# A change to a kernel

A Trainium2 kernel in raw Bass. Each change is traced through the code before it is run; then its result is given, and at the end why.

## The inputs

From the reference program:

~~~python
kernel_name = 'mk_prb_d1_jaxref_r2_d10c29'
_drawn_inputs = setup_inputs
def setup_inputs(seed: int=0):
    np.random.seed(seed)
    _w = jnp.asarray
    def _L0_attn_setup():
        import jax, jax.numpy as jnp
        import numpy as np
        B, S, D, H = (4, 1024, 512, 16)
        HD = D // H
        key = jax.random.key(seed)
        ks = jax.random.split(key, 5)
        s = 1.0 / np.sqrt(D)
        return {'x': jax.random.normal(ks[0], (B, S, D), dtype=jnp.float32), 'W_attn': jax.random.normal(ks[1], (D, 3 * D), dtype=jnp.float32) * s, 'b_attn': jnp.zeros((3 * D,), dtype=jnp.float32), 'W_proj': jax.random.normal(ks[2], (D, D), dtype=jnp.float32) * s, 'b_proj': jnp.zeros((D,), dtype=jnp.float32)}
    _L0_attn_in = _L0_attn_setup()
    def _L0_ffn_setup():
        import jax, jax.numpy as jnp
        import numpy as np
        BLOCK = 16
        _GRID = jnp.array([0.0, 0.5, 1.0, 1.5, 2.0, 3.0, 4.0, 6.0], dtype=jnp.float32)
        _MID = jnp.array([0.25, 0.75, 1.25, 1.75, 2.5, 3.5, 5.0], dtype=jnp.float32)
        def fp4_quant_dequant(x):
            shape = x.shape
            xb = x.reshape(shape[:-1] + (shape[-1] // BLOCK, BLOCK))
            scale = jnp.max(jnp.abs(xb), axis=-1, keepdims=True) / 6.0
            scale = jnp.maximum(scale, jnp.float32(1e-12))
            xn = xb / scale
            idx = jnp.searchsorted(_MID, jnp.abs(xn))
            q = _GRID[idx] * jnp.sign(xn) * scale
            return q.reshape(shape)
        def fp4_linear(x, w):
            xq = fp4_quant_dequant(x)
            wq = fp4_quant_dequant(w)
            return jnp.einsum('bsk,nk->bsn', xq, wq)
        key = jax.random.key(seed)
        k1, k2, k3, k4 = jax.random.split(key, 4)
        H, I = (512, 1408)
        x = jax.random.normal(k1, (4, 2048, H), dtype=jnp.float32)
        w_gate = jax.random.normal(k2, (I, H), dtype=jnp.float32) * 0.02
        w_up = jax.random.normal(k3, (I, H), dtype=jnp.float32) * 0.02
        w_down = jax.random.normal(k4, (H, I), dtype=jnp.float32) * 0.02
        return {'x': x, 'w_gate': w_gate, 'w_up': w_up, 'w_down': w_down}
    _L0_ffn_in = _L0_ffn_setup()
    _d = {'L0_attn_x': _L0_attn_in['x'], 'L0_attn_W_attn': _L0_attn_in['W_attn'], 'L0_attn_b_attn': _L0_attn_in['b_attn'], 'L0_attn_W_proj': _L0_attn_in['W_proj'], 'L0_attn_b_proj': _L0_attn_in['b_proj'], 'L0_ffn_w_gate': _L0_ffn_in['w_gate'], 'L0_ffn_w_up': _L0_ffn_in['w_up'], 'L0_ffn_w_down': _L0_ffn_in['w_down']}
    _x0 = _d['L0_attn_x']
    _d['L0_attn_x'] = jax.random.normal(jax.random.fold_in(jax.random.key(seed), 1), (8, 1024, 512), dtype=_x0.dtype)
    del _x0
    return _d
def setup_inputs(seed=0):
    import zlib
    import numpy as np
    out = dict(_drawn_inputs(seed))
    spreads = {'L0_attn_b_attn': (0.0, 0.1), 'L0_attn_b_proj': (0.0, 0.1)}
    factors = {}
    for name, (base, spread) in spreads.items():
        noise = np.random.default_rng([zlib.crc32(name.encode()), seed]).standard_normal(out[name].shape)
        drawn = base * np.exp(spread * noise) if base else spread * noise
        out[name] = jnp.asarray(drawn.astype(out[name].dtype))
    for name, factor in factors.items():
        out[name] = (out[name] * factor).astype(out[name].dtype)
    return out
~~~

## The kernel

This version passes the check below. Parts that the changes do not touch are left out, as marked.

~~~python
from contextlib import ExitStack
import concourse.bass as bass
from concourse import mybir
P = 128
ALU = mybir.AluOpType
ACT = mybir.ActivationFunctionType
AX = mybir.AxisListType
F32 = mybir.dt.float32
F32R = mybir.dt.float32r
BF16 = mybir.dt.bfloat16
HEADS = 16
EPS = 1e-5
MASKED = -1e30
BLK = 16
ROUND = float(2 ** 22)
TIE = 1.0 - 2.0 ** -24
MIN_SCALE = 1e-12
def attention(nc, x, w_attn, b_attn, w_proj, b_proj, qk_scratch, ones_scratch, inv_scratch, acc, norm_stats):
    B, S, D = x.shape
    HD = D // HEADS
    KC = D // P
    ST = S // P
    HG = P // HD
    G = HEADS // HG
    PAIRS = HEADS // 2
    HP = 2 * HD
    QC = 512
    NQ = S // QC
    PER = QC // P
    NQK = 2 * G * NQ
    SCALE = float(HD) ** -0.5
    KS = 3 * HD
    KM = KS + 2
    UNITS = [(c, kt, max(0, kt * P - c * QC)) for c in reversed(range(NQ)) for kt in range((c + 1) * PER)]
    NU = len(UNITS)
    ENDS = [i + 1 for i, (c, kt, _) in enumerate(UNITS) if kt == (c + 1) * PER - 1]
    ST_RING, PT_RING, SLOTS, XR = 3, 3, 4, 4
    TILES = 2 * ST
    TILE = [(h, q) for h in range(2) for t in range(ST // 2) for q in (ST - 1 - t, t)]
    SHARE = [2 if off == 0 else 1 if off < QC - P else 0 for _, _, off in UNITS]
    M_UNIT = ENDS[0] - 1
    EARLY = sum(SHARE[M_UNIT + 1:])
    INV_UNIT = 3
    assert sum(SHARE) == TILES and SHARE[M_UNIT] == 0
    def beside(p, u):
        first = TILES + EARLY + p * TILES + sum(SHARE[:u])
        return [divmod(n, TILES) for n in range(first, first + SHARE[u]) if n < PAIRS * TILES]
    AHEAD = 2 * NQ
    QK = [(g, r, c) for c in range(NQ) for g in range(AHEAD // 2) for r in range(2)]
    QK += [(g, r, c) for g in range(AHEAD // 2, G) for r in range(2) for c in range(NQ)]
    GROUP0 = max(i for i, (g, _, _) in enumerate(QK) if g == 0) + 1
    OUT = [*range(ST // 2, ST), *range(ST // 2)]
    PROJ = """QK0 QK1 QK2 T4 QK3 T5 V0 T6 V1 T7 V2 QK4 QK5 V3 QK6 V4 QK7 V5
              QK8 QK9 QK10 QK11 QK12 QK13 QK14 QK15 V6 V7""".split()
    PROJ = [(use.rstrip("0123456789"), int(use.lstrip("TQKV"))) for use in PROJ]
    DENSE = PROJ + [("N", t) for t in range(XR)] + [("P", k) for k in range(ST)]
    DN = {use: i for i, use in enumerate(DENSE)}
    ND = len(DENSE)
    assert NQ == 2 and XR == PER and AHEAD == ST - XR and len(QK) == NQK and len(PROJ) == NQK + ST + ST - XR
    assert ND % 2 == 0 and XR % 2 == 0 and (PAIRS * NU * 2) % ST_RING == 0 and (PAIRS * NU) % PT_RING == 0
    with ExitStack() as ctx:
        def sb(name, shape, dt=F32):
            return ctx.enter_context(nc.sbuf_tensor(name, shape, dt))
        def sem(name):
            return ctx.enter_context(nc.semaphore(name))
        wa = sb("wa", [P, 2, KC, 3 * D], F32R)
        wp = sb("wp", [P, KC, D])
# ... lines 68 to 70 left out
        xs = sb("xs", [P, XR, D])
        st6 = sb("st6", [P, 2, 6])
        mv = sb("mv", [P, ST, 2])
        arena = sb("arena", [P, 2, KC, S], F32R)
# ... lines 75 to 80 left out
        yt = sb("yt", [P, G, S])
        ysum = sb("ysum", [P, NQ, QC])
# ... lines 83 to 85 left out
        ob = sb("ob", [P, 2, D])
        ident = sb("ident", [P, P])
# ... lines 88 to 92 left out
        ps_dense = ctx.enter_context(nc.psum_tensor("ps_dense", [P, 2, 512], F32))
        ps_s = ctx.enter_context(nc.psum_tensor("ps_s", [P, S], F32))
        ps_st = ctx.enter_context(nc.psum_tensor("ps_st", [P, ST_RING, 512], F32))
        ps_y = ctx.enter_context(nc.psum_tensor("ps_y", [P, QC], F32))
# ... lines 97 to 102 left out
        x_in = [sem(f"a_x_in{i}") for i in range(XR)]
        bn_part = sem("a_bn_part")
        bn_tile = sem("a_bn_tile")
        var_eps = sem("a_var_eps")
        rstd = sem("a_rstd")
        normed = sem("a_normed")
        kept = sem("a_kept")
        d_full = sem("a_d_full")
        t_hi, t_lo = sem("a_t_hi"), sem("a_t_lo")
        qk_hi, qk_lo = sem("a_qk_hi"), sem("a_qk_lo")
        qk_out = [sem(f"a_qk_out{i}") for i in range(2)]
        v_done = sem("a_v_done")
# ... lines 115 to 121 left out
        st_exp = sem("a_st_exp")
        pv_done = sem("a_pv_done")
        y_copy = sem("a_y_copy")
# ... lines 125 to 128 left out
        last_inverted = sem("a_last_inverted")
        last_in = [sem(f"a_last_in{n}") for n in range(NQ)]
        y_div = sem("a_y_div")
        res_in = [sem(f"a_res_in{i}") for i in range(2)]
        o_res = sem("a_o_res")
        o_sum = sem("a_o_sum")
        o_out = [sem(f"a_o_out{i}") for i in range(2)]
        ONE = 1
        LOOPED = [*x_in, bn_part, bn_tile, var_eps, rstd, normed, kept, d_full, t_hi, t_lo, qk_hi, qk_lo, *qk_out,
                  v_done, *stack_in, s_full, s_max, m_full, m_hi, m_lo, m_in, st_full, st_exp, pv_done, y_copy, den_in, inverted,
                  last_inverted, *last_in, inv_out, inv_in, y_div, *res_in, o_res, o_sum, *o_out]
        DMA = 16
        LOADS = 7
        LOADS_AFTER = {6: 4, 7: 3, 9: 1, 11: 1, 12: 1, 13: 1, 14: 1}
        flat_pt = pt[:, :, :, :].rearrange("p r h n -> p (r h n)")
        def w_stage(k):
            return flat_pt[:, (k % 2) * 3 * D:(k % 2 + 1) * 3 * D]
        def stack(p):
            s = p % SLOTS
            return stack01[:, s] if s < 2 else arena[:, s - 2]
        def bank(kind, i):
            return ps_dense[:, DN[kind, i] % 2]
        def v_ones(t, p, h):
            first = (t * PAIRS + p) * 3 * HD + h * HP
            return v[:, first:first + HP]
        def y_rows(p, h):
            first = (p + h) % 2 * HP
            return (first, first + HD, first) if h == 0 else (first, first, first + HD)
        def over_heads():
            return stage[:, 0].rearrange("p a n -> p (a n)")
        def scores_bank(p, n):
            return ps_s[:, :] if p == 0 or n % 2 == 0 else ps_dense[:, 0]
        def y_bank(n):
            return ps_dense[:, 1] if n == 0 else ps_y[:, :]
        def filled(eng, b, kind, i, final=False):
            eng.wait_ge(d_full, b * ND + (ONE + XR + DN[kind, i] + 1 - (XR if final else 0)))
        X_BANK = [t % 2 if t < XR else DN["T", t] % 2 for t in range(ST)]
        HALVES = [(use, half) for use in PROJ for half in (0, 1)][-3 - TILES:-3]
        FIRST = {half: n for n, half in enumerate(HALVES)}
        NEEDS = {("QK", i): (c + 1) * PER for i, (_, _, c) in enumerate(QK)}
        NEEDS.update({("V", t): t + 1 for t in range(ST)})
        def batches(eng, body):
            with eng.Fori(0, B - 1) as b:
                body(b, False)
            body(B - 1, True)
        block = ctx.enter_context(nc.Block())
        @block.sync
        def _(sp):
# ... lines 177 to 180 left out
            rows = w_proj.rearrange("(k p) n -> p k n", p=P)
            sp.dma_start(wp[HD:P], rows[0:P - HD]).then_inc(b_load, DMA)
            sp.dma_start(wp[0:HD], rows[P - HD:P]).then_inc(b_load, DMA)
            sp.dma_start(bqk[:, :], b_attn[0:2 * D].rearrange("(g p) -> p g", p=P),
                         allow_slow_non_contiguous=True).then_inc(b_load, DMA)
# ... lines 186 to 192 left out
            def load_x(b, t):
                sp.wait_ge(t_hi, ONE + b * ST + max(t - XR + 1, 0))
                sp.dma_start(xs[:, t % XR], x[b, t * P:(t + 1) * P, :]).then_inc(x_in[t % XR], DMA)
# ... lines 196 to 200 left out
                def stack_loads(p):
                    g, o = p * 2 // HG, p * 2 % HG * HD
                    loads = [(stack(p)[j * HD:(j + 1) * HD, 2 * r:2 * r + 2],
                              qk_scratch[r, part, g, o:o + HP].rearrange("(h d) n -> d h n", h=2))
                             for r, parts in ((0, (0, 1, 0)), (1, (0, 0, 1))) for j, part in enumerate(parts)]
                    loads.append((stack(p)[KS:KM, 2:4], ones_scratch.unsqueeze(1).to_broadcast([2, 2, S])))
                    return [(p, *load) for load in loads]
                def load(p, dst, src):
                    sp.dma_start(dst.bitcast(F32), src).then_inc(stack_in[p % SLOTS], DMA)
                def maxima(p):
                    sp.wait_ge(m_lo, ONE + b * PAIRS + p + 1)
                    for j in range(2):
                        sp.dma_start(stack(p)[KS + j:KS + j + 1, 0:2].rearrange("o h (t n) -> o h t n", t=ST).bitcast(F32),
                                     mr[:, j].bitcast(F32)).then_inc(m_in, DMA)
# ... lines 215 to 238 left out
                def invert(p):
                    sp.wait_ge(y_copy, ONE + b * PAIRS * NQ + (p + 1) * NQ)
                    for h in range(2):
                        for n in range(NQ):
                            first = (h * S + UNITS[ENDS[n] - 1][0] * QC) // den.shape[1]
                            sp.dma_start(den[first:first + QC // den.shape[1], :],
                                         ysum[y_rows(p, h)[2]:y_rows(p, h)[2] + 1, n].rearrange("o (a k) -> o a k", k=den.shape[1]))\
                              .then_inc(den_in, DMA)
                    sp.wait_ge(inverted, ONE + b * (PAIRS - 1) + p + 1)
                    sp.dma_start(inv_scratch.rearrange("h (a k) -> (h a) k", k=den.shape[1]), inv[:, :]).then_inc(inv_out, DMA)
                    sp.wait_ge(inv_out, ONE + b * (PAIRS - 1) * DMA + (p + 1) * DMA)
                    for h in range(2):
                        sp.dma_start(over_heads()[y_rows(p, h)[1]:y_rows(p, h)[1] + HD].bitcast(F32),
                                     inv_scratch[h:h + 1, :].to_broadcast([HD, S])).then_inc(inv_in, DMA)
# ... lines 253 to 273 left out
        def _(pool):
# ... lines 275 to 289 left out
            def inv_std(b, t):
                pool.wait_ge(bn_tile, ONE + b * ST + t + 1)
                nc.gpsimd.tensor_tensor(mv[:, t, 1:2], mv[:, t, 1:2], eps[:, :], ALU.add).then_inc(var_eps, 1)
                pool.wait_ge(var_eps, ONE + b * ST + t + 1)
                nc.gpsimd.tensor_tensor(mv[:, t, 1:2], mv[:, t, 1:2], mhalf[:, :], ALU.pow).then_inc(rstd, 1)
            for t in range(XR):
                inv_std(0, t)
            def body(b, final):
                for t in range(XR, ST):
                    inv_std(b, t)
                def x_and_bias(t):
                    pool.wait_ge(res_in[t % 2], ONE + b * (ST // 2) * DMA + (t // 2 + 1) * DMA)
                    nc.gpsimd.tensor_tensor(res[:, t % 2], res[:, t % 2], bp[:, :], ALU.add).then_inc(o_res, 1)
                for t in range(2):
                    x_and_bias(t)
                pool.wait_ge(o_res, ONE + b * ST + 2)
                for p in range(PAIRS):
                    for n in range(NQ):
                        c = UNITS[ENDS[n] - 1][0]
                        cols = slice(c * QC, (c + 1) * QC)
                        if p == PAIRS - 1:
                            pool.wait_ge(last_in[n], ONE + b * 2 * DMA + 2 * DMA)
                        elif n == 0:
                            pool.wait_ge(inv_in, ONE + b * (PAIRS - 1) * 2 * DMA + (p + 1) * 2 * DMA)
                        for h in range(2):
                            rows = slice(y_rows(p, h)[1], y_rows(p, h)[1] + HD)
                            nc.gpsimd.tensor_tensor(yt[rows, p * 2 // HG, cols], ysum[rows, n],
                                                    over_heads()[rows, cols].bitcast(F32), ALU.mult).then_inc(y_div, 1)
                    if p == PAIRS - 3 and not final:
                        pool.wait_ge(y_div, ONE + b * PAIRS * NQ * 2 + (p + 1) * NQ * 2)
                        for t in range(XR):
                            inv_std(b + 1, t)
                        pool.wait_ge(rstd, ONE + (b + 1) * ST + XR)
                pool.wait_ge(y_div, ONE + b * PAIRS * NQ * 2 + PAIRS * NQ * 2)
                for t in range(2, ST):
                    x_and_bias(t)
            batches(pool, body)
        @block.vector
        def _(dve):
# ... lines 329 to 333 left out
            def stats(b, t):
                dve.wait_ge(x_in[t % XR], ONE + b * (ST // XR) * DMA + (t // XR + 1) * DMA)
                nc.vector.bn_stats(st6[:, t % 2], xs[:, t % XR]).then_inc(bn_part, 1)
                if t == 0:
                    dve.wait_ge(kept, ONE + b)
                dve.wait_ge(bn_part, ONE + b * ST + t + 1)
                nc.vector.memset(carrier[:, :], 0.0)
                nc.vector.bn_aggr(mv[:, t], st6[:, t % 2]).then_inc(bn_tile, 1)
            def norm(b, t):
                dve.wait_ge(rstd, ONE + b * ST + t + 1)
                nc.vector.tensor_scalar(xs[:, t % XR], xs[:, t % XR], mv[:, t, 0:1], mv[:, t, 1:2],
                                        ALU.subtract, ALU.mult).then_inc(normed, 1)
            def low_of_x(b, t):
                dve.wait_ge(t_hi, ONE + b * ST + t + 1)
                cols = slice(t * P, (t + 1) * P)
                nc.vector.tensor_tensor(arena[:, 1, :, cols], ps_dense[:, X_BANK[t]].rearrange("p (k n) -> p k n", k=KC),
                                        arena[:, 0, :, cols].bitcast(F32), ALU.subtract).then_inc(t_lo, 1)
            for t in range(XR):
                stats(0, t)
# ... lines 353 to 356 left out
            def body(b, final):
                def row_max(p, n):
                    h, q = TILE[n]
                    dve.wait_ge(s_full, ONE + b * PAIRS * TILES + p * TILES + n + 1)
                    nc.vector.tensor_reduce(mx[:, h * ST + q:h * ST + q + 1], scores_bank(p, n)[:, 0:(q + 1) * P], axis=AX.X,
                                            op=ALU.max, negate=True).then_inc(s_max, 1)
                def split_max(p):
                    dve.wait_ge(m_full, ONE + b * PAIRS + p + 1)
                    dve.wait_ge(m_in, ONE + b * PAIRS * 2 * DMA + p * 2 * DMA)
                    nc.vector.tensor_copy(mr[:, 0], ps_s[0:TILES, 0:P]).then_inc(m_hi, 1)
                    dve.wait_ge(m_hi, ONE + b * PAIRS + p + 1)
                    nc.vector.tensor_tensor(mr[:, 1], ps_s[0:TILES, 0:P], mr[:, 0].bitcast(F32),
                                            ALU.subtract).then_inc(m_lo, 1)
                def leave(p, n):
                    dve.wait_ge(y_div, ONE + b * PAIRS * NQ * 2 + max((p - 1) * NQ * 2 + (n + 1) * 2, 0))
                    dve.wait_ge(pv_done, ONE + b * PAIRS * NU + p * NU + ENDS[n])
                    nc.vector.tensor_copy(ysum[:, n], y_bank(n)).then_inc(y_copy, 1)
                def invert_last(n):
                    dve.wait_ge(o_out[n], ONE + b * (ST // 2) * DMA)
                    dve.wait_ge(y_copy, ONE + b * PAIRS * NQ + (PAIRS - 1) * NQ + n + 1)
                    nc.vector.reciprocal(ob[:, n], ysum[:, n]).then_inc(last_inverted, 1)
                def invert(p):
                    dve.wait_ge(den_in, ONE + b * (PAIRS - 1) * 2 * NQ * DMA + (p + 1) * 2 * NQ * DMA)
                    nc.vector.reciprocal(inv[:, :], den[:, :]).then_inc(inverted, 1)
                def add(k):
                    if k >= 2:
                        dve.wait_ge(o_out[k % 2], ONE + b * (ST // 2) * DMA + (k // 2) * DMA)
                    if k == 1:
                        dve.wait_ge(y_div, ONE + b * PAIRS * NQ * 2 + PAIRS * NQ * 2)
                    dve.wait_ge(o_res, ONE + b * ST + k + 1)
                    filled(dve, b, "P", k, final)
                    nc.vector.tensor_tensor(ob[:, k % 2], bank("P", k), res[:, k % 2], ALU.add).then_inc(o_sum, 1)
                def low_of_qk(i):
                    g, r, c = QK[i]
                    dve.wait_ge(qk_hi, ONE + b * NQK + i + 1)
                    nc.vector.scalar_tensor_tensor(out=stage[:, i % 2, 1], in0=bank("QK", i),
                                                   scalar=bqk[:, r * G + g:r * G + g + 1],
                                                   in1=stage[:, i % 2, 0].bitcast(F32), op0=ALU.add,
                                                   op1=ALU.subtract).then_inc(qk_lo, 1)
                def v_of(t):
                    filled(dve, b, "V", t)
                    dst = v[:, t * PAIRS * 3 * HD:(t + 1) * PAIRS * 3 * HD].rearrange("p (a n) -> p a n", a=PAIRS)
                    nc.vector.tensor_tensor(dst[:, :, HD:3 * HD], bank("V", t).rearrange("p (a n) -> p a n", a=PAIRS),
                                            bv[:, :].rearrange("p (a n) -> p a n", a=PAIRS), ALU.add).then_inc(v_done, 1)
                def keep():
                    dve.wait_ge(rstd, ONE + b * ST + ST)
                    nc.vector.tensor_copy(norm_stats[:, bass.ds(b * ST, ST), :], mv[:, :, :]).then_inc(kept, 1)
                aside = {("QK", 0): [(stats, b, 4)], ("QK", 1): [(norm, b, 4), (stats, b, 5)],
                         ("QK", 2): [(norm, b, 5), (stats, b, 6)], ("QK", 3): [(norm, b, 6), (stats, b, 7)],
# ... lines 406 to 419 left out
                for p in range(PAIRS):
                    for u in range(NU):
                        tiles = beside(p, u)
                        for n in tiles[:1]:
                            row_max(*n)
                        if u in ENDS:
                            leave(p, ENDS.index(u))
                            if p == PAIRS - 1:
                                invert_last(0)
                        if u == 0 and p:
                            leave(p - 1, NQ - 1)
                        for n in tiles[1:]:
                            row_max(*n)
# ... lines 433 to 436 left out
                        if p == PAIRS - 1 and not final:
                            if u < XR:
                                stats(b + 1, u)
                            if u in (5, 6):
                                for t in range(XR // 2):
                                    norm(b + 1, u % 5 * XR // 2 + t)
                leave(PAIRS - 1, NQ - 1)
                if not final:
                    for t in range(XR):
# ... lines 446 to 451 left out
        def _(act):
            for k in range(KC):
                act.wait_ge(w_load[k % 2], (k // 2 + 1) * DMA)
                nc.scalar.activation(wa[:, 0, k], w_stage(k), ACT.Copy).then_inc(w_hi, 1)
            act.wait_ge(w_lo, KC)
            act.wait_ge(b_load, 5 * DMA)
            def high_of_x(t):
                nc.scalar.activation(arena[:, 0, :, t * P:(t + 1) * P],
                                     ps_dense[:, X_BANK[t]].rearrange("p (k n) -> p k n", k=KC), ACT.Copy).then_inc(t_hi, 1)
            for t in range(XR):
                act.wait_ge(d_full, ONE + t + 1)
                high_of_x(t)
            def body(b, final):
                for kind, i in PROJ:
                    if kind == "T":
                        filled(act, b, "T", i)
                        high_of_x(i)
                    if kind != "QK":
                        continue
                    g, r, _ = QK[i]
                    act.wait_ge(qk_out[i % 2], ONE + b * (NQK // 2) * DMA + (i // 2) * DMA)
                    filled(act, b, "QK", i)
                    nc.scalar.activation(stage[:, i % 2, 0], bank("QK", i), ACT.Identity,
                                         bias=bqk[:, r * G + g:r * G + g + 1]).then_inc(qk_hi, 1)
                def load(k):
                    t = OUT[k]
                    act.wait_ge(o_sum, ONE + b * ST + max(k - 1, 0))
                    act.dma_start(res[:, k % 2], x[b, t * P:(t + 1) * P, :]).then_inc(res_in[k % 2], DMA)
                for k in range(2):
                    load(k)
                for w in range(PAIRS * NU):
                    off = UNITS[w % NU][2]
                    act.wait_ge(pv_done, ONE + b * PAIRS * NU + max(w - PT_RING + 1, 0))
                    for h in range(2):
                        act.wait_ge(st_full, ONE + b * PAIRS * NU * 2 + 2 * w + h + 1)
                        nc.scalar.activation(pt[:, w % PT_RING, h, 0:QC - off],
                                             ps_st[:, (2 * w + h) % ST_RING, 0:QC - off], ACT.Exp,
                                             scale=SCALE).then_inc(st_exp, 1)
                if not final:
                    for t in range(XR):
                        filled(act, b, "N", t)
                        high_of_x(t)
                for k, t in enumerate(OUT):
                    act.wait_ge(o_sum, ONE + b * ST + k + 1)
                    act.dma_start(acc[b, t * P:(t + 1) * P, :], ob[:, k % 2]).then_inc(o_out[k % 2], DMA)
                    if k + 2 < ST:
                        load(k + 2)
            batches(act, body)
            for i in range(2):
                act.wait_ge(o_out[i], ONE + B * (ST // 2) * DMA)
        @block.tensor
        def _(pe):
            pe.wait_ge(w_lo, KC)
            pe.wait_ge(b_load, 5 * DMA)
            pe.wait_ge(consts, 2)
            def transpose_x(b, t):
                pe.wait_ge(normed, ONE + b * ST + t + 1)
                for k in range(KC):
                    last = nc.tensor.transpose(ps_dense[:, X_BANK[t], k * P:(k + 1) * P],
                                               xs[:, t % XR, k * P:(k + 1) * P], ident[:, :])
                last.then_inc(d_full, 1)
            for t in range(XR):
                if t >= 2:
                    pe.wait_ge(t_lo, ONE + t - 1)
                transpose_x(0, t)
            def body(b, final):
                def emptied(kind, i):
                    n = DN[kind, i] - 2
                    if n < 0:
                        pe.wait_ge(o_sum, ONE + b * ST)
                        return
                    k, j = DENSE[n - (XR if final and kind == "P" and i < 2 else 0)]
                    if k == "N":
                        pe.wait_ge(t_lo, ONE + (b + 1) * ST + j + 1)
                        return
                    s, per = {"T": (t_lo, ST), "QK": (qk_lo, NQK), "V": (v_done, ST), "P": (o_sum, ST)}[k]
                    pe.wait_ge(s, ONE + b * per + j + 1)
                def split_product(use, left, right):
                    terms = [(k, lh, rh) for k in range(KC) for lh, rh in ((0, 0), (0, 1), (1, 0))]
                    for n, (k, lh, rh) in enumerate(terms):
                        if n == len(terms) // 2 and (use, 0) in FIRST:
                            scores(0, FIRST[use, 0])
                        last = nc.tensor.matmul(bank(*use), left(lh, k), right(rh, k), start=n == 0, stop=n == len(terms) - 1)
                    last.then_inc(d_full, 1)
                    if (use, 1) in FIRST:
                        scores(0, FIRST[use, 1])
# ... lines 538 to 554 left out
                def maxima(p):
                    pe.wait_ge(s_max, ONE + b * PAIRS * TILES + (p + 1) * TILES)
                    nc.tensor.transpose(ps_s[:, 0:P], mx[:, :], ident[:, :]).then_inc(m_full, 1)
# ... lines 558 to 570 left out
                def times_v(p, u):
                    c, kt, off = UNITS[u]
                    n = 0 if u < ENDS[0] else 1
                    if kt == 0:
                        pe.wait_ge(y_copy, ONE + b * PAIRS * NQ + max(p * NQ + n - 1, 0))
                    w = p * NU + u
                    pe.wait_ge(st_exp, ONE + b * PAIRS * NU * 2 + 2 * w + 2)
                    for h in range(2):
                        row = y_rows(p, h)[0]
                        last = nc.tensor.matmul(y_bank(n)[row:row + HP, off:QC], v_ones(kt, p, h),
                                                pt[:, w % PT_RING, h, 0:QC - off], start=kt == 0,
                                                stop=kt == (c + 1) * PER - 1)
                    last.then_inc(pv_done, 1)
                split = 0
                for use in PROJ:
                    kind, i = use
                    if kind == "T":
                        emptied(*use)
                        transpose_x(b, i)
                        continue
                    emptied(*use)
                    if NEEDS[use] > split:
                        split = NEEDS[use]
                        pe.wait_ge(t_lo, ONE + b * ST + split)
                    if kind == "QK":
                        g, r, c = QK[i]
# ... lines 597 to 601 left out
                    if use == PROJ[-2]:
                        maxima(0)
                pe.wait_ge(v_done, ONE + b * ST + ST)
                for n in range(EARLY):
                    scores(1, n)
# ... lines 607 to 619 left out
                        maxima(p + 1)
                times_v(PAIRS - 1, NU - 1)
                if not final:
                    for t in range(XR):
                        emptied("N", t)
                        if t == 1:
                            pe.wait_ge(y_copy, ONE + b * PAIRS * NQ + (PAIRS - 1) * NQ + 1)
                        transpose_x(b + 1, t)
                for k, t in enumerate(OUT):
                    emptied("P", k)
                    if k % PER == 0:
                        pe.wait_ge(y_div, ONE + b * PAIRS * NQ * 2 + (PAIRS - 1) * NQ * 2 + (k // PER + 1) * 2)
                    for g in range(G):
                        last = nc.tensor.matmul(bank("P", k), yt[:, g, t * P:(t + 1) * P], wp[:, g, :],
                                                start=g == 0, stop=g == G - 1)
                    last.then_inc(d_full, 1)
            batches(pe, body)
def feed_forward(nc, x, w_gate, w_up, w_down, acc, norm_stats, out):
    N, D = x.shape
    F = w_gate.shape[0]
    KC, FC = D // P, F // P
    NT = N // P
    CH = [(f, min(512, F - f)) for f in range(0, F, 512)]
    DR = D // P
    TR = [(f, min(8, FC - f)) for f in range(0, FC, 8)]
    assert len(CH) == 3 and len(TR) == 2
    X_AT = FC * 3 * 2 // 3
    DMA = 16
    ONE = 1
    with ExitStack() as ctx:
        def sb(name, shape, dt=F32):
            return ctx.enter_context(nc.sbuf_tensor(name, shape, dt))
        def sem(name):
            return ctx.enter_context(nc.semaphore(name))
# ... lines 654 to 670 left out
        ident = sb("f_ident", [P, P])
        ps = ctx.enter_context(nc.psum_tensor("f_ps", [P, 3, 2, 512], F32))
        ps_o = ctx.enter_context(nc.psum_tensor("f_ps_o", [P, D], F32))
# ... lines 674 to 680 left out
        x_in, a_in, o_out = sem("f_x_in"), sem("f_a_in"), sem("f_o_out")
# ... lines 682 to 692 left out
        def blocks(a):
            return a.rearrange("p (n k) -> p n k", k=BLK)
        def wide(a):
            return a.unsqueeze(2).to_broadcast([P, a.shape[1], BLK])
        LINKS = 5
        def quantise(chain, base, src, t, d, a, sc, scaled, absed, abs_value, done):
            step = [0]
            def link(ins):
                step[0] += 1
                ins.then_inc(chain, 1)
                nc.vector.wait_ge(chain, base + step[0])
# ... lines 704 to 716 left out
        def parts(cols):
            return [(f, min(4, cols // P - f)) for f in range(0, cols // P, 4)]
        GU_PARTS, D_PARTS = len(parts(D)), len(parts(F))
# ... lines 720 to 730 left out
            def load_x(t):
                sp.dma_start(xt[:, :], x[bass.ds(t * P, P), :]).then_inc(x_in, DMA)
            def load_acc(t):
                sp.dma_start(at[:, :], acc[bass.ds(t * P, P), :]).then_inc(a_in, DMA)
            def store(t):
                sp.wait_ge(o_add, t + 1)
                sp.dma_start(out[bass.ds(t * P, P), :], ot[:, :]).then_inc(o_out, DMA)
# ... lines 738 to 753 left out
        def _(pool):
            pool.memset(ident[:, :], 0.0).then_inc(zeroed, 1)
            pool.wait_ge(zeroed, 1)
            pool.affine_select(out=ident[:, :], in_=ident[:, :], compare_op=ALU.not_equal, fill=1.0,
                               base=0, pattern=[[-1, P]], channel_multiplier=1).then_inc(consts, 1)
        def out_of(w_gu, j, f, n):
            if w_gu < 2:
                return lambda part: wgu[:, part, w_gu, f:f + n, bass.ds(j * P, P)]
            return lambda part: wd[:, part, f:f + n, bass.ds(j * P, P)]
        def weight_tiles(eng, one):
            with eng.Fori(0, FC) as j:
                for gu in range(2):
                    one(gu, j, j * 2 * GU_PARTS + gu * GU_PARTS, parts(D), j * 2 + gu)
            with eng.Fori(0, DR) as j:
                one(2, j, j * D_PARTS + 2 * FC * GU_PARTS, parts(F), j + 2 * FC)
        @block.vector
        def _(dve):
            def one(w, j, first, some, tile):
                cols = D if w < 2 else F
                dve.wait_ge(w_in, tile * DMA + DMA)
                quantise(w_chain, tile * LINKS, h[:, 0:cols], ht[:, 0:cols], hd[:, 0:cols], ha[:, 0:cols],
                         hs[:, :, 0:cols // BLK], w_t, w_abs, tile + 1, (w_d, tile + 1, w_q))
                for n, (f, k) in enumerate(some):
                    dst = out_of(w, j, f, k)
                    dve.wait_ge(w_hi, first + n + 1)
                    nc.vector.tensor_tensor(dst(1), ps[:, n, 0, 0:k * P].rearrange("p (k n) -> p k n", k=k),
                                            dst(0).bitcast(F32), ALU.subtract).then_inc(w_lo, 1)
            weight_tiles(dve, one)
            def quantise_x(t):
                dve.wait_ge(x_in, t * DMA + DMA)
                if not isinstance(t, int) or t:
                    dve.wait_ge(xt_lo, t)
                nc.vector.tensor_scalar(xd[:, :], xt[:, :], norm_stats[:, bass.ds(t, 1), 0], norm_stats[:, bass.ds(t, 1), 1],
                                        ALU.subtract, ALU.mult).then_inc(x_n, 1)
                dve.wait_ge(x_n, t + 1)
                quantise(x_chain, t * LINKS, xd[:, :], xq[:, :], xd[:, :], xa[:, :], xsc, x_t, x_abs, t + 1,
                         (x_d, t + 1, x_q))
            def quantise_h(t):
                dve.wait_ge(h_mul, t * 3 + 3)
                quantise(h_chain, t * LINKS, h[:, :], ht[:, :], hd[:, :], ha[:, :], hs, h_t, h_abs, t + 1,
                         (h_d, t + 1, h_q))
            def times_up(t, c):
                f, n = CH[c]
                dve.wait_ge(s_done, t * 3 + c + 1)
                nc.vector.tensor_tensor(h[:, f:f + n], silu[:, c, 0:n], ps[:, [0, 1, 1][c], 1, 0:n],
                                        ALU.mult).then_inc(h_mul, 1)
            def low_of_h(t, n):
                f, k = TR[n]
                dve.wait_ge(ht_hi, t * 2 + n + 1)
                slot = ps[:, [2, 0][n]].rearrange("p a b -> p (a b)")[:, 0:k * P].rearrange("p (k n) -> p k n", k=k)
                nc.vector.tensor_tensor(hqt[:, 1, f:f + k], slot, hqt[:, 0, f:f + k].bitcast(F32),
                                        ALU.subtract).then_inc(ht_lo, 1)
            def low_of_x(t):
                dve.wait_ge(xt_hi, t + 1)
                nc.vector.tensor_tensor(xqt[:, 1], ps[:, 2, 0].rearrange("p (k n) -> p k n", k=KC),
                                        xqt[:, 0].bitcast(F32), ALU.subtract).then_inc(xt_lo, 1)
            def add(t):
                dve.wait_ge(a_in, t * DMA + DMA)
                dve.wait_ge(o_full, t + 1)
                if not isinstance(t, int) or t:
                    dve.wait_ge(o_out, t * DMA)
                nc.vector.tensor_tensor(ot[:, :], ps_o[:, :], at[:, :], ALU.add).then_inc(o_add, 1)
# ... lines 816 to 844 left out
            def one(w, j, first, some, tile):
                cols = D if w < 2 else F
                act.wait_ge(w_t, ONE + tile + 1)
                nc.scalar.activation(ha[:, 0:cols], ht[:, 0:cols], ACT.Abs, scale=ROUND).then_inc(w_abs, 1)
                for n, (f, k) in enumerate(some):
                    act.wait_ge(w_full, first + n + 1)
                    nc.scalar.activation(out_of(w, j, f, k)(0), ps[:, n, 0, 0:k * P].rearrange("p (k n) -> p k n", k=k),
                                         ACT.Copy).then_inc(w_hi, 1)
            weight_tiles(act, one)
            def abs_x(t):
                act.wait_ge(x_t, t + 1)
                nc.scalar.activation(xa[:, :], xq[:, :], ACT.Abs, scale=ROUND).then_inc(x_abs, 1)
            def abs_h(t):
                act.wait_ge(h_t, t + 1)
                nc.scalar.activation(ha[:, :], ht[:, :], ACT.Abs, scale=ROUND).then_inc(h_abs, 1)
            def silu_of(t, c):
                f, n = CH[c]
                act.wait_ge(gu_full, t * 3 + c + 1)
                nc.scalar.activation(silu[:, c, 0:n], ps[:, [0, 1, 1][c], 0, 0:n], ACT.Silu).then_inc(s_done, 1)
            def high_of_h(t, n):
                f, k = TR[n]
                act.wait_ge(ht_full, t * 2 + n + 1)
                slot = ps[:, [2, 0][n]].rearrange("p a b -> p (a b)")[:, 0:k * P].rearrange("p (k n) -> p k n", k=k)
                nc.scalar.activation(hqt[:, 0, f:f + k], slot, ACT.Copy).then_inc(ht_hi, 1)
            def high_of_x(t):
                act.wait_ge(xt_full, t + 1)
                nc.scalar.activation(xqt[:, 0], ps[:, 2, 0].rearrange("p (k n) -> p k n", k=KC), ACT.Copy).then_inc(xt_hi, 1)
# ... lines 872 to 896 left out
            def one(w, j, first, some, tile):
                pe.wait_ge(w_q, tile + 1)
                pe.wait_ge(w_lo, ONE + first)
                for n, (f, k) in enumerate(some):
                    for i in range(k):
                        last = nc.tensor.transpose(ps[:, n, 0, i * P:(i + 1) * P], ht[:, (f + i) * P:(f + i + 1) * P],
                                                   ident[:, :])
                    last.then_inc(w_full, 1)
            weight_tiles(pe, one)
            def transpose_x(t):
                pe.wait_ge(x_q, t + 1)
                for k in range(KC):
                    last = nc.tensor.transpose(ps[:, 2, 0, k * P:(k + 1) * P], xq[:, k * P:(k + 1) * P], ident[:, :])
                last.then_inc(xt_full, 1)
            def transpose_h(t, n):
                f, k = TR[n]
                for i in range(k):
                    last = nc.tensor.transpose(ps[:, [2, 0][n], i // 4, i % 4 * P:(i % 4 + 1) * P],
                                               ht[:, (f + i) * P:(f + i + 1) * P], ident[:, :])
                last.then_inc(ht_full, 1)
            def gate_up(t, c):
                f, n = CH[c]
                for gu in range(2):
                    terms = [(k, a, b) for k in range(KC) for a, b in ((0, 0), (0, 1), (1, 0))]
                    for i, (k, a, b) in enumerate(terms):
                        last = nc.tensor.matmul(ps[:, [0, 1, 1][c], gu, 0:n], xqt[:, a, k], wgu[:, b, gu, k, f:f + n],
                                                start=i == 0, stop=i == len(terms) - 1)
                last.then_inc(gu_full, 1)
            def down(t, next_x=False):
                terms = [(k, a, b) for k in range(FC) for a, b in ((0, 0), (0, 1), (1, 0))]
                for i, (k, a, b) in enumerate(terms):
                    if next_x and i == X_AT:
                        transpose_x(t + 2)
                    last = nc.tensor.matmul(ps_o[:, :], hqt[:, a, k], wd[:, b, k], start=i == 0, stop=i == len(terms) - 1)
                last.then_inc(o_full, 1)
# ... lines 932 to 966 left out
def layer(nc, x, w_attn, b_attn, w_proj, b_proj, w_gate, w_up, w_down, out):
    B, S, D = x.shape
    groups = D // P
    with ExitStack() as ctx:
        qk_scratch = nc.dram_tensor("qk_scratch", (2, 2, groups, P, S), F32).ap()
        ones_scratch = nc.dram_tensor("ones_scratch", (2, S), F32).ap()
        inv_scratch = nc.dram_tensor("inv_scratch", (2, S), F32).ap()
        acc = nc.dram_tensor("acc_scratch", (B, S, D), F32).ap()
        norm_stats = ctx.enter_context(nc.sbuf_tensor("norm_stats", [P, B * S // P, 2], F32))
        attention(nc, x, w_attn, b_attn, w_proj, b_proj, qk_scratch, ones_scratch, inv_scratch, acc, norm_stats)
        flat = "b s d -> (b s) d"
        feed_forward(nc, x.rearrange(flat), w_gate, w_up, w_down, acc.rearrange(flat), norm_stats, out.rearrange(flat))
_INS = ["L0_attn_x", "L0_attn_W_attn", "L0_attn_b_attn", "L0_attn_W_proj", "L0_attn_b_proj",
        "L0_ffn_w_gate", "L0_ffn_w_up", "L0_ffn_w_down"]
def kernel(**inputs):
# ... lines 982 to 987 left out
    for name in _INS:
        a = _np.ascontiguousarray(inputs[name])
        arrays[f"in_{name}"] = a
        args.append(nc.dram_tensor(f"in_{name}", a.shape, _mybir.dt.from_np(a.dtype), kind="ExternalInput").ap())
    shape = tuple(inputs["L0_attn_x"].shape)
    args.append(nc.dram_tensor("out_0", shape, _mybir.dt.float32, kind="ExternalOutput").ap())
# ... lines 994 to 997 left out
~~~

## The check

Each version is built for the chip and then run in the instruction-level simulator with its race detector on. The run must end, and the outputs must be finite and agree with the reference within bounds. A version can fail by a data race, a semaphore race, a deadlock, NaN or inf, wrong values, a read of memory that it has not written, or a refusal by the build. The simulator fills memory that was never written with NaN and refuses most reads of bytes that still belong to an earlier tile.

## Change 1, to the kernel above

~~~diff
--- before.py
+++ after.py
@@ -53,11 +53,11 @@
     PROJ = """QK0 QK1 QK2 T4 QK3 T5 V0 T6 V1 T7 V2 QK4 QK5 V3 QK6 V4 QK7 V5
               QK8 QK9 QK10 QK11 QK12 QK13 QK14 QK15 V6 V7""".split()
     PROJ = [(use.rstrip("0123456789"), int(use.lstrip("TQKV"))) for use in PROJ]
-    DENSE = PROJ + [("N", t) for t in range(XR)] + [("P", k) for k in range(ST)]
+    DENSE = [use for use in PROJ if use[0] != "T"] + [("P", k) for k in range(ST)]
     DN = {use: i for i, use in enumerate(DENSE)}
     ND = len(DENSE)
     assert NQ == 2 and XR == PER and AHEAD == ST - XR and len(QK) == NQK and len(PROJ) == NQK + ST + ST - XR
-    assert ND % 2 == 0 and XR % 2 == 0 and (PAIRS * NU * 2) % ST_RING == 0 and (PAIRS * NU) % PT_RING == 0
+    assert ND % 2 == 0 and (PAIRS * NU * 2) % ST_RING == 0 and (PAIRS * NU) % PT_RING == 0
     with ExitStack() as ctx:
         def sb(name, shape, dt=F32):
             return ctx.enter_context(nc.sbuf_tensor(name, shape, dt))
@@ -108,6 +108,7 @@
         normed = sem("a_normed")
         kept = sem("a_kept")
         d_full = sem("a_d_full")
+        t_full = sem("a_t_full")
         t_hi, t_lo = sem("a_t_hi"), sem("a_t_lo")
         qk_hi, qk_lo = sem("a_qk_hi"), sem("a_qk_lo")
         qk_out = [sem(f"a_qk_out{i}") for i in range(2)]
@@ -134,7 +135,7 @@
         o_sum = sem("a_o_sum")
         o_out = [sem(f"a_o_out{i}") for i in range(2)]
         ONE = 1
-        LOOPED = [*x_in, bn_part, bn_tile, var_eps, rstd, normed, kept, d_full, t_hi, t_lo, qk_hi, qk_lo, *qk_out,
+        LOOPED = [*x_in, bn_part, bn_tile, var_eps, rstd, normed, kept, d_full, t_full, t_hi, t_lo, qk_hi, qk_lo, *qk_out,
                   v_done, *stack_in, s_full, s_max, m_full, m_hi, m_lo, m_in, st_full, st_exp, pv_done, y_copy, den_in, inverted,
                   last_inverted, *last_in, inv_out, inv_in, y_div, *res_in, o_res, o_sum, *o_out]
         DMA = 16
@@ -160,9 +161,10 @@
             return ps_s[:, :] if p == 0 or n % 2 == 0 else ps_dense[:, 0]
         def y_bank(n):
             return ps_dense[:, 1] if n == 0 else ps_y[:, :]
-        def filled(eng, b, kind, i, final=False):
-            eng.wait_ge(d_full, b * ND + (ONE + XR + DN[kind, i] + 1 - (XR if final else 0)))
-        X_BANK = [t % 2 if t < XR else DN["T", t] % 2 for t in range(ST)]
+        def filled(eng, b, kind, i):
+            eng.wait_ge(d_full, ONE + b * ND + DN[kind, i] + 1)
+        def x_bank(t):
+            return ps_st[:, t % ST_RING]
         HALVES = [(use, half) for use in PROJ for half in (0, 1)][-3 - TILES:-3]
         FIRST = {half: n for n, half in enumerate(HALVES)}
         NEEDS = {("QK", i): (c + 1) * PER for i, (_, _, c) in enumerate(QK)}
@@ -308,6 +310,7 @@
                         c = UNITS[ENDS[n] - 1][0]
                         cols = slice(c * QC, (c + 1) * QC)
                         if p == PAIRS - 1:
+                            pool.wait_ge(y_copy, ONE + b * PAIRS * NQ + p * NQ + n + 1)
                             pool.wait_ge(last_in[n], ONE + b * 2 * DMA + 2 * DMA)
                         elif n == 0:
                             pool.wait_ge(inv_in, ONE + b * (PAIRS - 1) * 2 * DMA + (p + 1) * 2 * DMA)
@@ -346,7 +349,7 @@
             def low_of_x(b, t):
                 dve.wait_ge(t_hi, ONE + b * ST + t + 1)
                 cols = slice(t * P, (t + 1) * P)
-                nc.vector.tensor_tensor(arena[:, 1, :, cols], ps_dense[:, X_BANK[t]].rearrange("p (k n) -> p k n", k=KC),
+                nc.vector.tensor_tensor(arena[:, 1, :, cols], x_bank(t).rearrange("p (k n) -> p k n", k=KC),
                                         arena[:, 0, :, cols].bitcast(F32), ALU.subtract).then_inc(t_lo, 1)
             for t in range(XR):
                 stats(0, t)
@@ -373,8 +376,13 @@
                     nc.vector.tensor_copy(ysum[:, n], y_bank(n)).then_inc(y_copy, 1)
                 def invert_last(n):
                     dve.wait_ge(o_out[n], ONE + b * (ST // 2) * DMA)
-                    dve.wait_ge(y_copy, ONE + b * PAIRS * NQ + (PAIRS - 1) * NQ + n + 1)
-                    nc.vector.reciprocal(ob[:, n], ysum[:, n]).then_inc(last_inverted, 1)
+                    if n == 0:
+                        dve.wait_ge(pv_done, ONE + b * PAIRS * NU + (PAIRS - 1) * NU + ENDS[n])
+                        src = y_bank(n)
+                    else:
+                        dve.wait_ge(y_copy, ONE + b * PAIRS * NQ + (PAIRS - 1) * NQ + n + 1)
+                        src = ysum[:, n]
+                    nc.vector.reciprocal(ob[:, n], src).then_inc(last_inverted, 1)
                 def invert(p):
                     dve.wait_ge(den_in, ONE + b * (PAIRS - 1) * 2 * NQ * DMA + (p + 1) * 2 * NQ * DMA)
                     nc.vector.reciprocal(inv[:, :], den[:, :]).then_inc(inverted, 1)
@@ -384,7 +392,7 @@
                     if k == 1:
                         dve.wait_ge(y_div, ONE + b * PAIRS * NQ * 2 + PAIRS * NQ * 2)
                     dve.wait_ge(o_res, ONE + b * ST + k + 1)
-                    filled(dve, b, "P", k, final)
+                    filled(dve, b, "P", k)
                     nc.vector.tensor_tensor(ob[:, k % 2], bank("P", k), res[:, k % 2], ALU.add).then_inc(o_sum, 1)
                 def low_of_qk(i):
                     g, r, c = QK[i]
@@ -423,9 +431,9 @@
                         for n in tiles[:1]:
                             row_max(*n)
                         if u in ENDS:
-                            leave(p, ENDS.index(u))
                             if p == PAIRS - 1:
                                 invert_last(0)
+                            leave(p, ENDS.index(u))
                         if u == 0 and p:
                             leave(p - 1, NQ - 1)
                         for n in tiles[1:]:
@@ -437,9 +445,9 @@
                         if p == PAIRS - 1 and not final:
                             if u < XR:
                                 stats(b + 1, u)
-                            if u in (5, 6):
-                                for t in range(XR // 2):
-                                    norm(b + 1, u % 5 * XR // 2 + t)
+                            if u == 6:
+                                for t in range(XR):
+                                    norm(b + 1, t)
                 leave(PAIRS - 1, NQ - 1)
                 if not final:
                     for t in range(XR):
@@ -455,17 +463,16 @@
                 nc.scalar.activation(wa[:, 0, k], w_stage(k), ACT.Copy).then_inc(w_hi, 1)
             act.wait_ge(w_lo, KC)
             act.wait_ge(b_load, 5 * DMA)
-            def high_of_x(t):
+            def high_of_x(b, t):
+                act.wait_ge(t_full, ONE + b * ST + t + 1)
                 nc.scalar.activation(arena[:, 0, :, t * P:(t + 1) * P],
-                                     ps_dense[:, X_BANK[t]].rearrange("p (k n) -> p k n", k=KC), ACT.Copy).then_inc(t_hi, 1)
+                                     x_bank(t).rearrange("p (k n) -> p k n", k=KC), ACT.Copy).then_inc(t_hi, 1)
             for t in range(XR):
-                act.wait_ge(d_full, ONE + t + 1)
-                high_of_x(t)
+                high_of_x(0, t)
             def body(b, final):
                 for kind, i in PROJ:
                     if kind == "T":
-                        filled(act, b, "T", i)
-                        high_of_x(i)
+                        high_of_x(b, i)
                     if kind != "QK":
                         continue
                     g, r, _ = QK[i]
@@ -489,8 +496,7 @@
                                              scale=SCALE).then_inc(st_exp, 1)
                 if not final:
                     for t in range(XR):
-                        filled(act, b, "N", t)
-                        high_of_x(t)
+                        high_of_x(b + 1, t)
                 for k, t in enumerate(OUT):
                     act.wait_ge(o_sum, ONE + b * ST + k + 1)
                     act.dma_start(acc[b, t * P:(t + 1) * P, :], ob[:, k % 2]).then_inc(o_out[k % 2], DMA)
@@ -505,14 +511,13 @@
             pe.wait_ge(b_load, 5 * DMA)
             pe.wait_ge(consts, 2)
             def transpose_x(b, t):
+                pe.wait_ge(t_lo, ONE + b * ST + max(t - ST_RING + 1, 0))
                 pe.wait_ge(normed, ONE + b * ST + t + 1)
                 for k in range(KC):
-                    last = nc.tensor.transpose(ps_dense[:, X_BANK[t], k * P:(k + 1) * P],
-                                               xs[:, t % XR, k * P:(k + 1) * P], ident[:, :])
-                last.then_inc(d_full, 1)
+                    last = nc.tensor.transpose(x_bank(t)[:, k * P:(k + 1) * P], xs[:, t % XR, k * P:(k + 1) * P],
+                                               ident[:, :])
+                last.then_inc(t_full, 1)
             for t in range(XR):
-                if t >= 2:
-                    pe.wait_ge(t_lo, ONE + t - 1)
                 transpose_x(0, t)
             def body(b, final):
                 def emptied(kind, i):
@@ -520,11 +525,8 @@
                     if n < 0:
                         pe.wait_ge(o_sum, ONE + b * ST)
                         return
-                    k, j = DENSE[n - (XR if final and kind == "P" and i < 2 else 0)]
-                    if k == "N":
-                        pe.wait_ge(t_lo, ONE + (b + 1) * ST + j + 1)
-                        return
-                    s, per = {"T": (t_lo, ST), "QK": (qk_lo, NQK), "V": (v_done, ST), "P": (o_sum, ST)}[k]
+                    k, j = DENSE[n]
+                    s, per = {"QK": (qk_lo, NQK), "V": (v_done, ST), "P": (o_sum, ST)}[k]
                     pe.wait_ge(s, ONE + b * per + j + 1)
                 def split_product(use, left, right):
                     terms = [(k, lh, rh) for k in range(KC) for lh, rh in ((0, 0), (0, 1), (1, 0))]
@@ -585,7 +587,6 @@
                 for use in PROJ:
                     kind, i = use
                     if kind == "T":
-                        emptied(*use)
                         transpose_x(b, i)
                         continue
                     emptied(*use)
@@ -620,19 +621,29 @@
                         maxima(p + 1)
                 times_v(PAIRS - 1, NU - 1)
                 if not final:
+                    pe.wait_ge(st_exp, ONE + b * PAIRS * NU * 2 + PAIRS * NU * 2)
                     for t in range(XR):
-                        emptied("N", t)
-                        if t == 1:
-                            pe.wait_ge(y_copy, ONE + b * PAIRS * NQ + (PAIRS - 1) * NQ + 1)
                         transpose_x(b + 1, t)
-                for k, t in enumerate(OUT):
+                def output(k, groups):
+                    t = OUT[k]
+                    for g in groups:
+                        last = nc.tensor.matmul(bank("P", k), yt[:, g, t * P:(t + 1) * P], wp[:, g, :],
+                                                start=g == 0, stop=g == G - 1)
+                    if g == G - 1:
+                        last.then_inc(d_full, 1)
+                pe.wait_ge(y_div, ONE + b * PAIRS * NQ * 2 + (G - 1) * (HG // 2) * NQ * 2)
+                pe.wait_ge(y_copy, ONE + b * PAIRS * NQ + (PAIRS - 1) * NQ + 1)
+                for k in range(2):
                     emptied("P", k)
+                    output(k, range(G - 1))
+                for k in range(ST):
                     if k % PER == 0:
                         pe.wait_ge(y_div, ONE + b * PAIRS * NQ * 2 + (PAIRS - 1) * NQ * 2 + (k // PER + 1) * 2)
-                    for g in range(G):
-                        last = nc.tensor.matmul(bank("P", k), yt[:, g, t * P:(t + 1) * P], wp[:, g, :],
-                                                start=g == 0, stop=g == G - 1)
-                    last.then_inc(d_full, 1)
+                    if k < 2:
+                        output(k, [G - 1])
+                    else:
+                        emptied("P", k)
+                        output(k, range(G))
             batches(pe, body)
 def feed_forward(nc, x, w_gate, w_up, w_down, acc, norm_stats, out):
     N, D = x.shape
~~~

### Trace

Step 1. The hunks, in order.
- DENSE loses its T and N entries; the `XR % 2` assert goes.
- New semaphore `t_full`, also put in LOOPED.
- `filled` loses its XR offset and `final`; `X_BANK` in `ps_dense` becomes `x_bank(t)` = `ps_st[:, t % ST_RING]`.
- Pool, last pair: an added `y_copy` wait.
- `low_of_x` reads `x_bank`.
- `invert_last(0)` reads `y_bank(0)` after `pv_done` and is called before `leave(7, 0)`.
- `add` drops `final`.
- The four next-batch `norm` calls gather at u == 6.
- `high_of_x(b, t)` waits on `t_full`.
- `transpose_x` waits on `t_lo`, writes `ps_st`, increments `t_full`; `emptied` loses its T and N cases.
- PE tail: a `st_exp` wait, the transposes, then output products 0 and 1 split into groups 0..2 and group 3.

Step 2. Constants. D=512, S=1024, HD=32, KC=4, ST=8, HG=4, G=4, PAIRS=8, NQ=2, PER=4. UNITS has 8 units for c=1, then 4 for c=0: NU=12, ENDS=[8,12]. SHARE sums to 10+1+1+0 plus 2+1+1+0 = 16 = TILES, and EARLY=4. The new DENSE holds 16 QK, 8 V and 8 P, so ND=32 and the parity assert holds.

Step 3. Does `d_full` still count as its waiters expect? Increments per batch come from `split_product` (24 uses) and from `output` at g == 3 (8), giving 32. Transposes no longer raise it. QK0 of batch 0 waits for 1+0+1; P7 of batch b waits for 1+32b+32. `output(0, range(3))` ends on g=2 and does not increment, so P0 and P1 each count once and in order. The final batch has the same 32, so dropping the shift is right. Closed by `if g == G - 1: last.then_inc(d_full, 1)`.

Step 4. Dense banks. The non-T order is QK0..QK3, V0, V1, V2, QK4, and so on, with V6 at 22 and V7 at 23. `emptied` for V0 (4) waits for QK2; for P0 (24) it waits for V6 in `v_done`; for P2 (26) it waits for P0 in `o_sum`. QK0 and QK1 take the n < 0 branch and wait for all `o_sum` of earlier batches. `HALVES` falls inside the tail of PROJ, where no T stands, and scores of pair 0 use `ps_s`. Scores of pair 1 enter bank 0 only after the `v_done` wait for 8. No dense bank is overwritten early.

Step 5. The `ps_st` ring for transposes. Tiles 0,1,2 take banks 0,1,2; tile 3 returns to bank 0. `transpose_x` for t=3 waits `t_lo` >= 1+8b+1, tile 0 read; t=4 (bank 1) waits 1+8b+2; t=7 (bank 1) waits 1+8b+5, which covers tile 4. DVE's `low_of_x` follows `t_hi`, so both readers are past. `x_bank` is [128, 512], split as k=4, n=128: legal, and each tile fits one bank.

Step 6. Can a transpose meet score tiles in the same ring? Next-batch tiles 0..3 come after `times_v(7, 11)`, which already waits `st_exp` 192 in the batch, and the new wait names the same 8*12*2 = 192. Tiles 4..7 go in during PROJ, when no exponent remains unread. In the other direction, the last projections need `NEEDS` = 8, so PE waits `t_lo` for all eight tiles before the later pairs begin. The transposed score calls are partly left out (lines 607 to 619), but they stand after `pe.wait_ge(v_done, ONE + b * ST + ST)`. No overlap on the printed lines.

Step 7. `t_full`. PE raises it 4 times before the loop, 4 per body for T4..T7, and 4 for b+1. ACT waits 1+8b+t+1 in the same order. The ONE start is supplied through LOOPED; the code that applies it is left out, but the list contains the name. The `xs` reload still waits `t_hi`, which now follows `t_full`, so the transpose has read the slot. `arena` doubles as stack slots 2 and 3; ACT writes it for b+1 only after transposes placed behind all score matmuls, so that read is over as well.

Step 8. `invert_last(0)` now runs before `leave(7, 0)`, whose `y_div` wait for 26 used to stand ahead of `last_inverted`. Could the SP transfer of the reciprocals overwrite `over_heads()` while Pool still reads pair 6? `y_rows(6, ·)[1]` gives rows 32..63 and 64..95; `y_rows(7, ·)[1]` gives 96..127 and 0..31. They are disjoint. Pair 5 uses pair 7's rows, and `leave(6, 1)`, issued at p=7, u=0, waits `y_div` 24, all of pair 5. The SP lines themselves are left out, but the rows that Pool reads settle the destination.

Step 9. The same move took `y_copy` out of the path to Pool: `last_in[0]` no longer implies that `ysum[:, 0]` is copied. Pool's new wait is 1+16b+14+n+1, exactly `leave(7, n)`. DVE's `leave(7, 0)` waits only on pair 6's divisions, so there is no cycle.

Step 10. Reading `y_bank(0)`, PSUM bank 1, with VectorE: one PSUM input and an SBUF output are legal. `pv_done` 12*7+8 covers all of c=1; kt=0 has off=0 and the two heads fill all 128 rows, so every element is written. The next PE writer is P1, behind `y_copy` 15, raised by the copy issued after the reciprocal. The Trainium skill's PSUM page makes that queue strict FIFO, and its VectorE page has the next op waiting for the pipe, so the earlier read is done.

Step 11. Early output. Does `y_div` reach far enough? (G-1)*(HG//2)*NQ*2 = 24: pairs 0..5, groups 0..2 of `yt`. Bank 0 last held odd score tiles of pair 7; `maxima(7)` waited for all their `s_max`. Bank 1 is freed by `y_copy` 15. Groups 0..2 start with start=True in their own bank and group 3 adds with start=False. The two open groups lie in different banks, so the PSUM page's clearing rule (one bank per `first_mm`) leaves each alone.

Step 12. `ob[:, 0]` holds the reciprocals until the DMA is done. `add(0)` waits for P0, whose group 3 waits `y_div` 28+2, thus after `last_in[0]`. `add(1)` waits for 32. OUT's first four tiles are c=1 columns, matching n=0; k=4 waits for n=1.

Step 13. Deadlock? The regrouped norms at u == 6 follow the stats at u = 0..3; Pool's `inv_std(b+1)` sits after pair 5 and needs only those stats, and DVE up to u=6 needs `y_div` 24 at most. Transpose 3 needs `low_of_x(b+1, 0)`, which needs tile 0's ACT copy and stands on DVE behind `leave(7, 1)`, whose waits (pair 6's divisions and `times_v(7, 11)`) need no transpose. DVE's tail is partly left out, but the old order also made the third transpose wait for `t_lo` of the first. PE's `y_copy` 15 needs `leave(7, 0)`, which needs pair 6's division and no later PE work. No cycle appears.

Step 14. Weighing: no fault was found. The riskiest new access is the reciprocal taken from PSUM ahead of `leave`, closed by the disjoint `y_rows` and by Pool's added `y_copy` wait; next is the transpose ring in `ps_st`, closed by the `t_lo` and `st_exp` waits. What remains uncertain is confined to omitted SP, PE and DVE lines. The forecast is a pass.

Verdict before the run: it passes the check (chance of passing: 87 in 100).

### Result

The version passed the check.

## Why change 1 passed

A near version failed with a data race:

~~~text
RaceCondition: Single-core race (core 0)
READ(ysum) without proper synchronization with prior op WRITE(ysum) which is DVE instruction #252, but this READ is only synchronized with DVE instructions through #251.
Prior Instruction I-1999 : DVE TensorCopy wait:S[a_pv_done]>=R[DVE_tmp_1991] out=[dt.float32@ysum_set:[[1024, 128], [1, 512]]] in=[dt.float32@ps_dense_set+512:[[1024, 128], [1, 512]]]  update:S[a_y_copy]++1
Current Instruction I-902 :  PL TensorTensor wait:S[a_last_in0]>=R[Pool_tmp_899] out=[dt.float32@yt_set+396800:[[4096, 32], [1, 512]]] in=[dt.float32@ysum_set+98304:[[1024, 32], [1, 512]], dt.float32@stage_set+197120:[[2048, 32], [1, 512]]] op=AluOpType.mult  update:S[a_y_div]++1
~~~

From that version to this one (the hunks that bear on the fault; 12 others are left out):

~~~diff
--- before.py
+++ after.py
@@ -309,4 +311,5 @@
                         cols = slice(c * QC, (c + 1) * QC)
                         if p == PAIRS - 1:
+                            pool.wait_ge(y_copy, ONE + b * PAIRS * NQ + p * NQ + n + 1)
                             pool.wait_ge(last_in[n], ONE + b * 2 * DMA + 2 * DMA)
                         elif n == 0:
~~~

The easiest place to break was Pool's use of `ysum` for the last pair. In the kernel before the change `leave(7, 0)` came first and `invert_last(0)` waited for its `y_copy`, so `last_in[0]` arriving implied that the copy was done. Now `invert_last(0)` reads `y_bank(0)` after `pv_done` and is issued before `leave`, so `last_in[0]` vouches only for the reciprocal.

The near version already had that order but lacked Pool's `y_copy` wait. Its message names the pair: I-1999, the DVE TensorCopy from `ps_dense_set+512` (bank 1) into `ysum`, and I-902, the Pool multiply waiting on `a_last_in0`. The offset 98304 / 1024 = 96 fits `y_rows(7, 0)[1]`, rows 96 to 127. The read is ordered through DVE #251, likely the reciprocal, while the copy is #252.

`pool.wait_ge(y_copy, ONE + b * PAIRS * NQ + p * NQ + n + 1)` closes it: at p=7, n=0 it asks for 1+16b+15, the count raised by that copy. No cycle follows, since the copy needs `y_div` 26, which Pool reaches before pair 7, and earlier PE work.

The rule, from the message and the code, is that a wait orders a reader only after what its semaphore's chain passed through. The 12 other hunks are left out, and the message names neither a transpose nor `ps_st`.

The trace in hindsight. The forecast was right. Step 9 decided it and named the exact dependence the near version broke.
Step 9 is false in "waits only on pair 6's divisions": `leave(7, 0)` waits for `y_div` 26, which needs just the n=0 divisions of pair 6, and for `pv_done` 92.
Step 10 is false in "the next op waiting for the pipe": the Trainium skill's VectorE page adds that an op that is not held starts earlier. The simulator pass leaves that point about the chip open.
Step 13 is right about `inv_std` itself in "needs only those stats", but the block around it first waits for `y_div` 24, which pair 5 has supplied.
Steps 6, 7, 8 and 13 rested partly on left-out lines; the pass settles the build and the simulated order there, nothing on a chip.

To carry over. When a producer's result is taken from an earlier source so that it no longer waits for a copy, find each reader that relied on that wait for the copied buffer and check that it now waits for the copy itself.
